# A change to a kernel

A Trainium2 kernel in raw Bass. Each change is traced through the code before it is run; then its result is given, and at the end why.

## The inputs

From the reference program:

~~~python
kernel_name = 'mk_sandwich_d2_jaxref_r8_2c8213'
~~~

The reference program's inputs, by name, type and shape:

~~~text
L0_attn_x: float32 [1, 1024, 256]
L0_attn_w_qkv: float32 [6144, 256]
L0_attn_w_out: float32 [256, 2048]
L0_ffn_W_up: float32 [1024, 256]
L0_ffn_W_gate: float32 [1024, 256]
L0_ffn_W_down: float32 [256, 1024]
L1_attn_Wdq: float32 [64, 256]
L1_attn_Wuq: float32 [256, 64]
L1_attn_Wdkv: float32 [64, 256]
L1_attn_Wuk: float32 [256, 64]
L1_attn_Wuv: float32 [256, 64]
L1_attn_Wo: float32 [256, 256]
L1_ffn_lut: float32 [16]
L1_ffn_gate_idx: int32 [688, 256]
L1_ffn_up_idx: int32 [688, 256]
L1_ffn_down_idx: int32 [256, 688]
~~~

## The kernel

This version passes the check below. Parts that the changes do not touch are left out, as marked.

~~~python
from contextlib import ExitStack
import concourse.bass as bass
from concourse import mybir
F32 = mybir.dt.float32
# ... lines 5 to 10 stand in the diff
P = 128
NT = 8
D = 256
H0 = 16
NU = 2 * H0
NE = 1024
NI = 688
NIP = 768
LN_EPS = 1e-5
# ... lines 20 to 25 stand in the diff
    def mark(self, *key):
        self.n += self.step
        self.at[key] = self.n
        if self.step == 1:
            self.ended[self.by] = (self.sem, self.n)
        return self.sem, self.n
# ... lines 32 to 38 left out
    def wait_ge(self, sem, value):
        if self.passed.get(sem.name, 0) < value:
            self.passed[sem.name] = value
            self.engine.wait_ge(sem, value)
    def each(self, tokens):
        for token in tokens:
            if token is not None:
                self.wait_ge(*token)
def f32(ap):
    return ap.bitcast(F32)
def unit(u):
    if u >= NU - 4:
        return H0 - 2 + u % 2, u % 4 // 2
    return u // 2, u % 2
# ... lines 53 to 58 left out
    todo, done_a, done_b = [], 0.0, 0.0
# ... lines 60 to 71 left out
def order_of_heads():
# ... lines 73 to 75 left out
    for m in range(3):
# ... lines 77 to 80 left out
        prep.append(("threshold", m))
        prep += width[10:11]
        prep += [("ternary", m, c) for c in range(4)]
        del width[0:11]
    prep += width
    prep += [("lut", t, v) for t in range(3, tables) for v in range(16)]
# ... lines 87 to 113 stand in the diff
    ends = {NU - 5: [("qk", z, 0, 0), ("qk", z, 1, 0), ("qk", z, 1, 1)],
            NU - 4: [("v", y, 2), ("v", y, 3), ("qk", y, 0, 1)],
            NU - 3: [("qk", z, 0, 1)], NU - 2: [], NU - 1: [], NU: []}
    for u in range(NU + 1):
        h, half = u // 2, u % 2
        h2 = h - h % 2
        proj = ([("qk", h2 + 1, 0, 0), ("qk", h2 + 1, 1, 0), ("qk", h2 + 1, 1, 1)],
                [("qk", h2 + 1, 0, 1), ("qk", h2 + 2, 1, 0), ("qk", h2 + 2, 1, 1)],
                [("qk", h2 + 2, 0, 0), ("v", h2 + 2, 0), ("v", h2 + 2, 1)],
                [("qk", h2 + 2, 0, 1), ("v", h2 + 2, 2), ("v", h2 + 2, 3)])[u % 4]
        proj = ends.get(u, proj)
        for step in (last if u == NU - 1 else order):
            what, j = step[0], int(step[1])
            if what == "S" and u + 1 < NU:
# ... lines 128 to 138 stand in the diff
            elif what == "O" and u > 0:
                todo.append(("out_proj", u - 1, j))
            elif what == "X" and j < len(proj):
                todo.append(proj[j])
            if step in slots and u > 0 and prep:
                left = len(slots) * (NU - 1 - u) - slots.index(step)
# ... lines 145 to 148 left out
            if u == NU and step in early:
                todo.append(("up_gate", 0, early[step], 0))
        if u + 1 < NU:
            todo.append(("row_inv", u + 1))
        if u % 4 == 1 and h2 + 3 < H0:
# ... lines 154 to 161 stand in the diff
def hidden_steps(f, steps):
    todo, unsplit, early = [], [], {(0, 0, 0), (0, 1, 0), (1, 0, 0), (1, 1, 0)}
    second = False
    for step in steps:
# ... lines 166 to 183 left out
    todo = [("stats", b1, 0, 4, 4), ("values_zero",), ("maxima_zero",), ("hidden", 0, 0), ("hidden", 1, 0)]
# ... lines 185 to 217 left out
        todo = []
# ... lines 219 to 240 left out
        todo = []
# ... lines 242 to 256 left out
    todo = [("down", 0, 2), ("down", 0, 3), ("stats", 2, 0, 4, 2), ("latent", 1, 0)]
# ... lines 258 to 280 left out
    todo = [("hidden", 0, 0)] + norms("norm_out", 3, 4, 4) + [("hidden", 1, 0), ("stats", 3, 1, 4, 2),
            ("stats", 3, 1, 6, 2), ("hidden", 2, 0), ("hidden", 3, 0)] + norms("norm_in", 3, 4, 4)
# ... lines 283 to 288 left out
def build(nc, a, out):
    with ExitStack() as top:
        ended = {}
        def signal(name, by, step=1):
            return Signal(top.enter_context(nc.semaphore(name)), ended, by, step)
        def landing(name):
            return signal(name, "DMA", 16)
        def sbuf(ctx, name, shape, dt=F32):
            return ctx.enter_context(nc.sbuf_tensor(name, shape, dt))
        ps = top.enter_context(nc.psum_tensor("ps", [P, 8, 512], F32))
        X = sbuf(top, "X", [P, NT, D])
        XN = sbuf(top, "XN", [P, NT, D])
        XH = sbuf(top, "XH", [P, 2, 1024], F32R)
        XL = sbuf(top, "XL", [P, 2, 1024], F32R)
        ident = sbuf(top, "ident", [P, P])
# ... lines 304 to 309 left out
        nb = sbuf(top, "nb", [P, 2, NT])
        mhalf = sbuf(top, "mhalf", [P, NT])
        tern = sbuf(top, "tern", [P, 3, 2048], BF16)
        tsc = sbuf(top, "tsc", [P, 16])
        tsum = sbuf(top, "tsum", [P, 12])
        wgu = sbuf(top, "wgu", [P, 4, NI])
# ... lines 316 to 330 stand in the diff
            rinv = sbuf(ctx, "rinv", [P, 8])
            OT = sbuf(ctx, "OT", [P, 3, 256])
            prw = sbuf(ctx, "prw", [P, NI])
            ptm = sbuf(ctx, "ptm", [P, 2, NI])
        QW = [sbuf(top, f"QW{i}", [P, 1024], F32R) for i in range(2)]
        KW = [sbuf(top, f"KW{i}", [P, 1024], F32R) for i in range(2)]
        VW = [sbuf(top, f"VW{i}", [P, 512], F32R) for i in range(2)]
        DW = [[sbuf(top, f"DW{m}{i}", [P, 2, P], F32R) for i in range(2)] for m in range(2)]
        pat = sbuf(top, "pat", [P, 16])
        CS = [sbuf(top, f"CS{m}", [P, 1024], F32R) for m in range(2)]
        VX = sbuf(top, "VX", [P, NT, 512])
        NM = sbuf(top, "NM", [P, 2, NT, P])
# ... lines 343 to 363 left out
        YS = tern[:, 1, :].bitcast(F32)
# ... lines 365 to 370 left out
        OB = ps[:, 7, :]
        YB = ps[:, 6:8, :].rearrange("p a n -> p (a n)")
        SI, HF, HH, HL = zip(ffn0_tiles, ffn1_tiles)
        SCALES = [(tsc[:, 0:1], tsc[:, 1:2], tsc[:, 2:3]), (1.0, 1.0, 1.0)]
# ... lines 375 to 381 left out
        def SB(n):
            return ps[:, 2 * (n % 2):2 * (n % 2) + 2, :].rearrange("p a n -> p (a n)")
# ... lines 384 to 394 left out
        wqk_in, wv_in, wo_in, raw_in = (landing(n) for n in ("wqk_in", "wv_in", "wo_in", "raw_in"))
        index_in = [landing(f"index_in{i}") for i in range(2)]
        l1_in = [landing(f"l1_in{i}") for i in range(8)]
        x_out = landing("x_out")
        half_set = signal("half_set", "POOL")
        bn_stat, bn_mean, ln_var, ln_neg = (signal(n, "DVE") for n in ("bn_stat", "bn_mean", "ln_var", "ln_neg"))
        ln_scale, ln_shift = (signal(n, "POOL") for n in ("ln_scale", "ln_shift"))
        out_normed, in_normed, x_hi = (signal(n, "ACT") for n in ("out_normed", "in_normed", "x_hi"))
# ... lines 403 to 410 stand in the diff
        abs_summed, ones_set, all_summed = signal("abs_summed", "ACT"), signal("ones_set", "POOL"), signal("all_summed", "PE")
        threshold = signal("threshold", "DVE")
        compared, tern_set = signal("compared", "DVE"), signal("tern_set", "POOL")
        picked, lut_added = signal("picked", "DVE"), signal("lut_added", "POOL")
        tern_wide_v, tern_wide_g = signal("tern_wide_v", "DVE"), signal("tern_wide_g", "POOL")
        uped, downed = signal("uped", "PE"), signal("downed", "PE")
# ... lines 417 to 444 left out
        BANK = {}
# ... lines 446 to 454 left out
        def take_work(step, release):
            i = take(step, "work", 3)
            BANK[step] = (i, free_work[i])
            free_work[i] = release
# ... lines 459 to 471 left out
        def mark_norms(what, *at):
# ... lines 473 to 487 left out
            elif what == "norm_in":
                in_normed.mark(*at)
            else:
# ... lines 491 to 496 stand in the diff
        for x in x_in:
            x.mark(0)
        ident_in.mark(0)
        lut_in.mark(0)
        wqk_in.mark(0)
        wv_in.mark(0)
# ... lines 503 to 506 left out
        for step in HEADS:
# ... lines 508 to 510 left out
            if what == "turn_in":
                turn_in_banks(take_work, *at)
            elif what == "split_wqk":
                h, = at
                w_hi.mark("qk", h)
                w_lo.mark("qk", h)
                if h + 1 < H0:
# ... lines 518 to 523 stand in the diff
                    wv_in.mark(h + 2)
            elif what == "split_wo":
                h, = at
                w_hi.mark("o", h)
                w_lo.mark("o", h)
                if h + 1 < H0:
# ... lines 530 to 534 left out
            elif what == "scores":
                i = take(step, "scores", 2)
                BANK[step] = (i, free_scores[i])
                scored.mark(*at)
                maxed.mark(*at)
                free_scores[i] = (exped.sem, exped.n + 1)
            elif what == "exp":
# ... lines 542 to 551 stand in the diff
                o_hi.mark(*at)
                o_lo.mark(*at)
            elif what == "out_proj":
                u, g = at
                h, half = unit(u)
                o_projected.mark(h, half, g)
# ... lines 558 to 599 left out
        def tern_wide(m):
# ... lines 601 to 633 left out
        for step in FFN0:
# ... lines 635 to 675 left out
        for step in LATENT:
# ... lines 677 to 790 left out
        for step in FFN1:
# ... lines 792 to 819 left out
        def _(e):
# ... lines 821 to 825 left out
            e.dma_start(wvr[:, :, :], a["wv"][:, 0, :, :]).then_inc(wv_in.sem, 16)
            e.dma_start(wor[:, :], a["wo"][:, 0, :]).then_inc(wo_in.sem, 16)
            for what, *at in HEADS:
# ... lines 829 to 832 left out
                elif what == "split_wv" and at[0] + 2 < H0:
                    h = at[0]
                    w.wait_ge(*w_lo["v", h])
                    e.dma_start(wvr[:, :, :], a["wv"][:, h // 2 + 1, :, :]).then_inc(wv_in.sem, 16)
                elif what == "split_wo" and at[0] + 1 < H0:
# ... lines 838 to 843 stand in the diff
                        w.wait_ge(*compared[m - 1, 3, 1])
                    e.dma_start(raw[:, 0:2048], a["tern"][:, m, :]).then_inc(raw_in.sem, 16)
            w.each(POINT["heads"].values())
# ... lines 847 to 859 left out
        def _(e):
            w = Waits(e)
            def three(dst, lh, ll, rh, rl, first, last):
                e.matmul(dst, lh, rh, start=first, stop=False)
                e.matmul(dst, lh, rl, start=False, stop=False)
                return e.matmul(dst, ll, rh, start=False, stop=last)
            def turn_in(b, half, bank_of):
                for k in range(2):
                    i, freed = BANK["turn_in", b, half, k]
                    bank = ps[:, bank_of + i, :]
                    w.each([freed, ident_in[0]])
                    for i in range(4):
                        t = 4 * half + i
                        w.wait_ge(*in_normed[b, t])
                        mm = e.transpose(bank[:, i * P:(i + 1) * P], XN[:, t, k * P:(k + 1) * P], ident[:, :])
                    mm.then_inc(x_turned.sem, 1)
            def up_gate(b, f, n, half):
# ... lines 877 to 880 left out
                for o, pairs in up_products(f, n, slice(half * 512, half * 512 + 512)):
                    for i, (l, m, need) in enumerate(pairs):
                        w.wait_ge(*need)
                        mm = e.matmul(ps[:, 2 * r + o, :], l, m, start=i == 0, stop=i == len(pairs) - 1)
                    mm.then_inc(uped.sem, 1)
            def down(f, j):
                i, freed = BANK["down", f, j]
                bank = ps[:, 6 + i, :]
                w.each([freed])
                for i in range(2):
                    ts = slice((2 * j + i) % 4 * P, (2 * j + i) % 4 * P + P)
                    for n in range(NTILE[f]):
                        pairs = down_products(f, n, ts)
                        for q, (l, m, need) in enumerate(pairs):
                            w.wait_ge(*need)
                            w.wait_ge(*h_lo[f, n, j // 2])
                            mm = e.matmul(bank[:, i * 256:i * 256 + 256], l, m, start=n == 0 and q == 0,
                                          stop=n == NTILE[f] - 1 and q == len(pairs) - 1)
                mm.then_inc(downed.sem, 1)
            for step in HEADS:
# ... lines 901 to 903 left out
                elif what == "qk":
# ... lines 905 to 910 left out
                    for k in range(2):
                        mm = three(ps[:, 4 + i, :], wqh[:, b, k, ws], wql[:, b, k, ws], XH[:, k, cs], XL[:, k, cs],
                                   k == 0, k == 1)
                    mm.then_inc(projected.sem, 1)
                elif what == "v":
                    h, j = at
                    i, freed = BANK[step]
                    bank = ps[:, 4 + i, :]
# ... lines 919 to 921 left out
                    for i in range(2):
                        ts = slice((2 * j + i) * P, (2 * j + i + 1) * P)
                        for k in range(2):
                            mm = three(bank[:, i * 256:i * 256 + 256], XH[:, k, ts], XL[:, k, ts],
                                       wvh[:, k, :], wvl[:, k, :], k == 0, k == 1)
                    mm.then_inc(projected.sem, 1)
                elif what == "scores":
# ... lines 929 to 931 left out
                    b, qs = h % 2, slice((4 * half + j) * P, (4 * half + j + 1) * P)
                    w.each([freed])
                    w.wait_ge(*qkv_lo["qk", h, 0, half])
                    w.wait_ge(*qkv_lo["qk", h, 1, 0])
                    w.wait_ge(*qkv_lo["qk", h, 1, 1])
                    for c in range(2):
# ... lines 938 to 961 stand in the diff
                    h, half = unit(u)
                    i, freed = BANK[step]
                    bank = ps[:, 4 + i, :]
                    w.each([freed])
                    w.wait_ge(*w_lo["o", h])
                    w.wait_ge(*o_lo[u])
                    for i in range(2):
                        ts = slice((2 * g + i) * P, (2 * g + i + 1) * P)
                        mm = three(bank[:, i * 256:i * 256 + 256], OH[:, ts], OL[:, ts],
                                   woh[:, h % 2, :], wol[:, h % 2, :], True, True)
                    mm.then_inc(o_projected.sem, 1)
# ... lines 973 to 982 left out
            for step in FFN0:
# ... lines 984 to 990 left out
                elif what == "fold_b":
                    i, freed = BANK[step]
                    w.each([freed, *L1_IN])
                    for k in range(2):
                        mm = e.matmul(ps[0:64, 6 + i, 0:P], wu[:, k, :], wk[:, k, :], start=k == 0, stop=k == 1)
                    mm.then_inc(folded.sem, 1)
# ... lines 997 to 1003 left out
                elif what == "fold_v":
                    i, freed = BANK[step]
                    w.each([freed])
                    for k in range(2):
                        mm = e.matmul(ps[:, 6 + i, :], wv[:, k, :], wo_p[:, k, :], start=k == 0, stop=k == 1)
                    mm.then_inc(folded.sem, 1)
            for step in LATENT:
# ... lines 1011 to 1019 left out
                elif what == "latent":
# ... lines 1021 to 1026 left out
                    for k in range(2):
                        mm = three(ps[:, i, :], DW[m][0][:, k, :], DW[m][1][:, k, :], XH[:, k, cs], XL[:, k, cs],
                                   k == 0, k == 1)
                    mm.then_inc(latent.sem, 1)
                elif what == "values":
# ... lines 1032 to 1036 left out
                    for q in range(2):
                        mm = e.matmul(ps[:, i, :], CS[1][:, t * P:t * P + P], VW[q][:, :], start=q == 0, stop=q == 1)
# ... lines 1039 to 1125 left out
                elif what == "heads_out":
# ... lines 1127 to 1130 left out
                    for n in range(4):
                        t = 4 * half + n
                        mm = e.transpose(ps[:, i, n * P:n * P + P], YS[:, t * P:t * P + P], ident[:, :])
# ... lines 1134 to 1143 left out
        def _(e):
            w = Waits(e)
            def norm_out(b, t):
                w.wait_ge(*ln_shift[b, 0, "tile", t])
                e.activation(XN[:, t, :], XN[:, t, :], ACT.Identity, bias=nb[:, 0, t:t + 1],
                             scale=rs[:, 0, t:t + 1]).then_inc(out_normed.sem, 1)
            def norm_in(b, t):
                w.wait_ge(*ln_shift[b, 1, "tile", t])
                e.activation(XN[:, t, :], X[:, t, :], ACT.Identity, bias=nb[:, 1, t:t + 1],
                             scale=rs[:, 1, t:t + 1]).then_inc(in_normed.sem, 1)
            def turn_in(b, half, bank_of):
                for k in range(2):
                    i = BANK["turn_in", b, half, k][0]
                    w.wait_ge(*x_turned[b, k, half])
                    e.copy(XH[:, k, half * 512:half * 512 + 512], ps[:, bank_of + i, :]).then_inc(x_hi.sem, 1)
            def hidden(f, n, half):
# ... lines 1160 to 1163 left out
                e.activation(SI[f][:, r, :], ps[:, 2 * r, :], ACT.Silu,
                             scale=SCALES[f][0]).then_inc(gate_on.sem, 1)
            def split_hidden(f, n, half):
# ... lines 1167 to 1170 left out
                e.copy(HH[f][:, n, :], HF[f][:, r, :]).then_inc(h_hi.sem, 1)
# ... lines 1172 to 1176 left out
            def silu_table():
                e.activation(tsc[:, 15:16], ident[:, 0:1], ACT.Silu)
            e.dma_start(ident[:, :], a["ident"]).then_inc(ident_in.sem, 16)
            e.dma_start(lut[:, :], a["lut"].rearrange("(a n) -> a n", a=1).broadcast_to([P, 16])).then_inc(lut_in.sem, 16)
            for step in HEADS:
# ... lines 1182 to 1188 left out
                elif what == "split_wqk":
                    h, = at
                    w.wait_ge(*wqk_in[h])
                    if h >= 2:
                        w.wait_ge(*projected["qk", h - 2, 0, 1])
# ... lines 1194 to 1200 stand in the diff
                elif what == "split_wo":
                    h, = at
                    w.wait_ge(*wo_in[h])
                    if h >= 2:
                        w.wait_ge(*o_projected[h - 2, 1, 1])
                    e.copy(woh[:, h % 2, :], wor[:, :]).then_inc(w_hi.sem, 1)
                elif what == "qk":
                    h, which, half = at
                    bank, cs = ps[:, 4 + BANK[step][0], :], slice(half * 512, half * 512 + 512)
                    w.wait_ge(*projected[step])
                    if h >= 2:
                        w.wait_ge(*scored[2 * (h - 2) + 1, 3])
                    e.mul((QH, KH)[which][:, h % 2, cs], bank, (SCALE0, 1.0)[which]).then_inc(qkv_hi.sem, 1)
                elif what == "v":
                    h, j = at
                    bank = ps[:, 4 + BANK[step][0], :].rearrange("p (i n) -> p i n", i=2)
                    w.wait_ge(*projected[step])
                    if h >= 4:
                        w.wait_ge(*attended[2 * (h - 4) + 3, 7])
# ... lines 1220 to 1245 stand in the diff
                    bank = ps[:, 4 + BANK[step][0], :]
                    w.wait_ge(*o_projected[h, half, g])
                    w.wait_ge(*inverted[u])
                    for i in range(2):
                        j = 2 * g + i
                        t, src = 4 * half + j, bank[:, i * 256:i * 256 + 256]
                        r = rinv[:, 4 * (u % 2) + j:4 * (u % 2) + j + 1]
                        if h == 0:
                            w.wait_ge(*x_turned[0, 1, 1])
                            e.mul(XN[:, t, :], src, r).then_inc(o_scaled.sem, 1)
                        else:
                            o, freed = OT_OF[h, t]
                            w.each([freed])
                            e.mul(OT[:, o, :], src, r).then_inc(o_scaled.sem, 1)
                elif what == "abs_sum":
# ... lines 1261 to 1263 left out
                    e.activation(ptm[:, 0, 0:512], raw[:, c * 512:c * 512 + 512], ACT.Abs,
                                 accum_out=tsum[:, 4 * m + c:4 * m + c + 1]).then_inc(abs_summed.sem, 1)
# ... lines 1266 to 1295 left out
            for step in LATENT:
# ... lines 1297 to 1307 left out
                elif what == "latent":
# ... lines 1309 to 1313 left out
                    e.activation(R1[:, r, :], ps[:, BANK[step][0], :], ACT.Identity,
                                 scale=pat[:, 0:1]).then_inc(l1_hi.sem, 1)
                elif what == "values":
                    t, = at
                    src = ps[:, BANK[step][0], :].rearrange("p (h c) -> p h c", h=16)
# ... lines 1319 to 1321 left out
                elif what == "project":
                    p, which, half = at
                    bank = ps[:, BANK[step][0], :]
# ... lines 1325 to 1328 left out
                    e.activation(R1[:, r, :], bank, ACT.Identity, bias=(0.0, pat[:, 6:7])[which],
                                 scale=pat[:, c:c + 1]).then_inc(l1_hi.sem, 1)
# ... lines 1331 to 1378 left out
        def _(e):
            w = Waits(e)
            def stats(b, o, t0, n):
                src, ts = (XN, X)[o], slice(t0, t0 + n)
# ... lines 1383 to 1394 left out
            def turn_in(b, half, bank_of):
                cs = slice(half * 512, half * 512 + 512)
                for k in range(2):
                    i = BANK["turn_in", b, half, k][0]
                    w.wait_ge(*x_hi[b, k, half])
                    e.tensor_tensor(XL[:, k, cs], ps[:, bank_of + i, :], f32(XH[:, k, cs]),
                                    ALU.subtract).then_inc(x_lo.sem, 1)
            def hidden(f, n, half):
# ... lines 1403 to 1407 left out
                e.scalar_tensor_tensor(out=HF[f][:, r, :], in0=ps[:, 2 * r + 1, :], scalar=SCALES[f][1],
                                       in1=SI[f][:, r, :], op0=ALU.mult, op1=ALU.mult).then_inc(h_mul.sem, 1)
            def split_hidden(f, n, half):
# ... lines 1411 to 1414 left out
                e.tensor_tensor(HL[f][:, n, :], HF[f][:, r, :], f32(HH[f][:, n, :]),
                                ALU.subtract).then_inc(h_lo.sem, 1)
            for step in HEADS:
# ... lines 1418 to 1424 left out
                elif what == "qk":
                    h, which, half = at
                    bank, cs = ps[:, 4 + BANK[step][0], :], slice(half * 512, half * 512 + 512)
                    hi, lo = ((QH, QL), (KH, KL))[which]
                    w.wait_ge(*qkv_hi[step])
                    if h >= 2:
                        w.wait_ge(*scored[2 * (h - 2) + 1, 3])
                    e.scalar_tensor_tensor(out=lo[:, h % 2, cs], in0=bank, scalar=(SCALE0, 1.0)[which],
                                           in1=f32(hi[:, h % 2, cs]), op0=ALU.mult,
                                           op1=ALU.subtract).then_inc(qkv_lo.sem, 1)
                elif what == "v":
                    h, j = at
                    b, js = (h // 2) % 2, slice(2 * j, 2 * j + 2)
                    bank = ps[:, 4 + BANK[step][0], :].rearrange("p (i n) -> p i n", i=2)
# ... lines 1439 to 1445 stand in the diff
                    c = 4 * (u % 2) + j
                    w.wait_ge(*scored[u, j])
                    if u >= 2:
                        w.wait_ge(*exped[u - 2, j])
                    e.tensor_reduce(nmax[:, c:c + 1], SB(BANK[step][0]), AX.X, ALU.max,
                                    negate=True).then_inc(maxed.sem, 1)
                elif what == "row_inv":
                    u, = at
                    c = 4 * (u % 2)
                    w.wait_ge(*exped[u, 3])
                    if u >= 2:
# ... lines 1457 to 1476 stand in the diff
                    e.tensor_reduce(tsc[:, 12 + m:13 + m], ps[:, 4 + BANK[step][0], 0:4], AX.X,
                                    ALU.add).then_inc(threshold.sem, 1)
                    w.wait_ge(*threshold[m, 0])
                    e.tensor_scalar(tsc[:, m:m + 1], tsc[:, 12 + m:13 + m], 1.0 / (D * NE), Q_EPS,
                                    ALU.mult, ALU.add).then_inc(threshold.sem, 1)
                    w.wait_ge(*threshold[m, 1])
                    e.tensor_scalar(tsc[:, 4 + m:5 + m], tsc[:, m:m + 1], 0.5, None,
                                    ALU.mult).then_inc(threshold.sem, 1)
                    e.tensor_scalar(tsc[:, 8 + m:9 + m], tsc[:, m:m + 1], -0.5, None,
                                    ALU.mult).then_inc(threshold.sem, 1)
# ... lines 1487 to 1497 left out
                elif what == "lut":
# ... lines 1499 to 1501 left out
                    if v == 0:
# ... lines 1503 to 1507 left out
                        e.tensor_scalar(dst, index_tile(t), 0.0, lut[:, 0:1], ALU.is_equal,
                                        ALU.mult).then_inc(picked.sem, 1)
                    else:
                        w.each([SUMS[step]])
                        e.tensor_scalar(ptm[:, v % 2, 0:n], index_tile(t), float(v), lut[:, v:v + 1], ALU.is_equal,
                                        ALU.mult).then_inc(picked.sem, 1)
# ... lines 1514 to 1542 left out
            for step in LATENT:
# ... lines 1544 to 1579 left out
                elif what == "row_max":
# ... lines 1581 to 1586 left out
                    src = ps[:, BANK[step][0], 0:n]
# ... lines 1588 to 1629 left out
                elif what == "split_dn":
# ... lines 1631 to 1634 left out
                    e.tensor_tensor(DL[n], wdn[:, n, :], f32(DN[n]), ALU.subtract).then_inc(dn_lo.sem, 1)
# ... lines 1636 to 1648 left out
        def _(e):
            w = Waits(e)
            def stats(b, o, t0, n):
# ... lines 1652 to 1654 left out
                if ("stats", b, o, t0, n) in POOL_DONE:
                    w.wait_ge(*POOL_DONE["stats", b, o, t0, n])
# ... lines 1657 to 1659 left out
                e.tensor_tensor(nb[:, o, ts], nm[:, o, ts], rs[:, o, ts], ALU.mult).then_inc(ln_shift.sem, 1)
            def keys_zero(step, i):
# ... lines 1662 to 1664 left out
                w.wait_ge(*POOL_DONE[step])
                for hh in range(2):
                    rows = slice(64 - 64 * hh, 128 - 64 * hh)
                    if hh == 1:
# ... lines 1669 to 1674 stand in the diff
                what, at = step[0], step[1:]
                if what == "stats":
                    stats(*at)
                elif what == "split_wqk":
                    h, = at
# ... lines 1680 to 1687 stand in the diff
                elif what == "split_wo":
                    h, = at
                    w.wait_ge(*w_hi["o", h])
                    e.tensor_tensor(wol[:, h % 2, :], wor[:, :], f32(woh[:, h % 2, :]),
                                    ALU.subtract).then_inc(w_lo.sem, 1)
                elif what == "out_proj":
                    u, g = at
                    h, half = unit(u)
                    for i in range(2):
                        t = 4 * half + 2 * g + i
                        if h > 0:
# ... lines 1699 to 1701 left out
                            e.tensor_tensor(XN[:, t, :], XN[:, t, :], OT[:, OT_OF[h, t][0], :],
                                            ALU.add).then_inc(o_added.sem, 1)
# ... lines 1704 to 1706 left out
                elif what == "ternary":
                    m, c = at
                    w.wait_ge(*compared[m, c, 1])
                    e.tensor_tensor(tern[:, m, c * 512:c * 512 + 512], ptm[:, 1, 0:512], ptm[:, 0, 0:512],
                                    ALU.subtract).then_inc(tern_set.sem, 1)
                elif what == "lut":
# ... lines 1713 to 1718 left out
                    else:
# ... lines 1720 to 1722 left out
                        e.tensor_tensor(dst, dst, ptm[:, v % 2, 0:n], ALU.add).then_inc(lut_added.sem, 1)
# ... lines 1724 to 1869 left out
~~~

## The check

Each version is built for the chip and then run in the instruction-level simulator with its race detector on. The run must end, and the outputs must be finite and agree with the reference within bounds. A version can fail by a data race, a semaphore race, a deadlock, NaN or inf, wrong values, a read of memory that it has not written, or a refusal by the build. The simulator fills memory that was never written with NaN and refuses most reads of bytes that still belong to an earlier tile.

## Change 1, to the kernel above

~~~diff
--- before.py
+++ after.py
@@ -5,6 +5,7 @@
 F32R = mybir.dt.float32r
 I32 = mybir.dt.int32
 BF16 = mybir.dt.bfloat16
+F16 = mybir.dt.float16
 ALU = mybir.AluOpType
 ACT = mybir.ActivationFunctionType
 AX = mybir.AxisListType
@@ -20,6 +21,8 @@
 Q_EPS = 1e-8
 SCALE0 = 128.0 ** -0.5
 NEG = -(2.0 ** 100)
+E_UP = 2.0 ** 15
+NE_RING = 3
 class Signal:
     def __init__(self, sem, ended, by, step=1):
         self.sem, self.ended, self.by, self.step, self.n, self.at = sem, ended, by, step, 0, {}
@@ -87,27 +90,27 @@
     todo = [("stats", 0, 1, 0, 4), ("stats", 0, 1, 4, 4), ("split_wqk", 0)]
     todo += [("norm_in", 0, t) for t in range(4)] + [("turn_in", 0, 0)]
     todo += [("norm_in", 0, t) for t in range(4, 8)] + [("turn_in", 0, 1)]
-    todo += [("split_wv", 0), ("split_wo", 0), ("split_wqk", 1)]
+    todo += [("square_wv", 0), ("norm_wv", 0), ("split_wo", 0), ("split_wqk", 1)]
     todo += [("qk", 0, which, half) for which, half in ((1, 0), (0, 0), (1, 1), (0, 1))]
+    todo += [("turn_norm", 0), ("split_wv", 0)]
     for j in range(4):
-        todo += [("scores", 0, j), ("v", 0, j), ("exp", 0, j)]
-    todo += [("row_inv", 0), ("split_wqk", 2), ("split_wv", 2)]
-    order = ("S0 T0 A6 T1 e0 A7 F0 S1 T2 X0 e1 A0 T3 S2 A1 O0 T4 e2 X1 A2 S3 T5 O1 e3 "
-             "A3 T6 A4 X2 T7 A5").split()
-    last = "T0 A6 T1 A7 F0 T2 A0 T3 O0 A1 T4 O1 A2 T5 A3 T6 A4 T7 A5".split()
+        todo += [("scores", 0, j), ("v", 0, j), ("exp", 0, j), ("split_e", 0, j)]
+    todo += [("row_inv", 0), ("split_wqk", 2), ("square_wv", 2), ("norm_wv", 2)]
+    order = ("S0 A5 e0 A6 S1 h0 A7 F0 e1 X0 h1 S2 A0 e2 X1 O0 h2 S3 A1 A2 e3 O1 X2 h3 A3 A4").split()
+    last = "A5 A6 A7 F0 A0 O0 A1 A2 O1 A3 A4".split()
     slots = ["F0", "A0", "O0", "A2", "A4"]
     out0 = [("norm_out", 1, t) for t in range(4)]
     in0 = [("norm_in", 1, t) for t in range(4)]
     beside = {
-        (NU - 1, "A6"): [("stats", 1, 0, 0, 4)],
-        (NU - 1, "T1"): [("tern_wide", 2)],
-        (NU - 1, "T2"): out0[0:2],
-        (NU - 1, "T3"): out0[2:4],
-        (NU - 1, "O0"): [("stats", 1, 1, 0, 4), ("tern_wide", 0)],
-        (NU - 1, "O1"): in0[0:2],
-        (NU - 1, "A2"): [("tern_wide", 1)],
-        (NU - 1, "T5"): in0[2:4],
-        (NU - 1, "T6"): [("silu_table", 0), ("turn_in", 1, 0)],
+        (NU - 1, "A5"): [("stats", 1, 0, 0, 4)],
+        (NU - 1, "A6"): [("tern_wide", 2)],
+        (NU - 1, "A7"): out0[0:2],
+        (NU - 1, "F0"): out0[2:4],
+        (NU - 1, "A0"): [("stats", 1, 1, 0, 4), ("tern_wide", 0)],
+        (NU - 1, "O0"): in0[0:2],
+        (NU - 1, "A1"): [("tern_wide", 1)],
+        (NU - 1, "A2"): in0[2:4],
+        (NU - 1, "A3"): [("silu_table", 0), ("turn_in", 1, 0)],
     }
     early = {"F0": 0, "O1": 1}
     y, z = H0 - 2, H0 - 1
@@ -128,11 +131,11 @@
                 todo.append(("scores", u + 1, j))
             elif what == "e" and u + 1 < NU:
                 todo.append(("exp", u + 1, j))
-            elif what == "T" and u < NU:
-                todo.append(("turn", u, j))
-            elif what == "A" and j < 6 and u < NU:
+            elif what == "h" and u + 1 < NU:
+                todo.append(("split_e", u + 1, j))
+            elif what == "A" and j < 5 and u < NU:
                 todo.append(("attend", u, j))
-            elif what == "A" and j >= 6 and u > 0:
+            elif what == "A" and j >= 5 and u > 0:
                 todo.append(("attend", u - 1, j))
             elif what == "F" and u > 0:
                 todo.append(("finish", u - 1))
@@ -154,8 +157,12 @@
             todo.append(("split_wqk", h2 + 3))
         if u % 4 == 3 and h2 + 4 < H0:
             todo.append(("split_wqk", h2 + 4))
+        if u % 4 == 3 and h2 + 4 < H0:
+            todo.append(("square_wv", h2 + 4))
         if u % 4 == 0 and u > 0 and h2 + 2 < H0:
-            todo.append(("split_wv", h2 + 2))
+            todo.append(("norm_wv", h2 + 2))
+        if u % 4 == 1 and h2 + 2 < H0:
+            todo += [("turn_norm", h2 + 2), ("split_wv", h2 + 2)]
         if half == 0 and h + 1 < H0:
             todo.append(("split_wo", h + 1))
     return todo + [("reuse", "heads")]
@@ -316,15 +323,20 @@
         wdn = sbuf(top, "wdn", [P, 6, D])
         lut = sbuf(top, "lut", [P, 16])
         with ExitStack() as ctx:
-            VH, VL = (sbuf(ctx, n, [P, 2, NT, 256], F32R) for n in ("VH", "VL"))
+            VH, VL = (sbuf(ctx, n, [P, 2, NT, 256], F16) for n in ("VH", "VL"))
             wqr = sbuf(ctx, "wqr", [P, 2, 256])
             wqh, wql = (sbuf(ctx, n, [P, 2, 2, 256], F32R) for n in ("wqh", "wql"))
             wvr = sbuf(ctx, "wvr", [P, 2, 256])
             wvh, wvl = (sbuf(ctx, n, [P, 2, 256], F32R) for n in ("wvh", "wvl"))
             wor = sbuf(ctx, "wor", [P, 256])
             woh, wol = (sbuf(ctx, n, [P, 2, 256], F32R) for n in ("woh", "wol"))
-            E = sbuf(ctx, "E", [P, 8, 1024])
-            EH, EL = (sbuf(ctx, n, [P, 3, 512], F32R) for n in ("EH", "EL"))
+            wvs = sbuf(ctx, "wvs", [P, 2, 256], F32R)
+            ones = sbuf(ctx, "ones", [P, P], F32R)
+            vp, vs = (sbuf(ctx, n, [P, 256]) for n in ("vp", "vs"))
+            vinv = sbuf(ctx, "vinv", [P, 2, 2])
+            E = sbuf(ctx, "E", [P, NE_RING, 1024])
+            EP = sbuf(ctx, "EP", [P, NE_RING, 2, 1024], F16)
+            ET16 = sbuf(ctx, "ET16", [P, 2, 16, 512], F16)
             OH, OL = (sbuf(ctx, n, [P, 512], F32R) for n in ("OH", "OL"))
             nmax = sbuf(ctx, "nmax", [P, 8])
             rsum = sbuf(ctx, "rsum", [P, 8])
@@ -403,8 +415,12 @@
         x_added, x_lo = (signal(n, "DVE") for n in ("x_added", "x_lo"))
         x_turned = signal("x_turned", "PE")
         w_hi, w_lo = signal("w_hi", "ACT"), signal("w_lo", "POOL")
-        projected, scored, e_turned, attended, o_projected = (
-            signal(n, "PE") for n in ("projected", "scored", "e_turned", "attended", "o_projected"))
+        projected, scored, attended, o_projected = (
+            signal(n, "PE") for n in ("projected", "scored", "attended", "o_projected"))
+        e_turned = [landing(f"e_turned{i}") for i in range(2)]
+        ones_in, v_squared, v_scaled = (signal(n, "POOL") for n in ("ones_in", "v_squared", "v_scaled"))
+        v_normed, norm_turned = signal("v_normed", "PE"), signal("norm_turned", "PE")
+        v_norm, v_power, v_factor, v_unit = (signal(n, "DVE") for n in ("v_norm", "v_power", "v_factor", "v_unit"))
         qkv_hi, exped, e_hi, o_hi, o_scaled = (signal(n, "ACT") for n in ("qkv_hi", "exped", "e_hi", "o_hi", "o_scaled"))
         qkv_lo, maxed, e_lo, o_lo, inverted = (signal(n, "DVE") for n in ("qkv_lo", "maxed", "e_lo", "o_lo", "inverted"))
         o_added = signal("o_added", "POOL")
@@ -491,6 +507,7 @@
                 return False
             return True
         half_set.mark(0)
+        ones_in.mark(0)
         for t in range(2):
             index_in[t].mark(t)
         lut_started = 1
@@ -518,6 +535,7 @@
                     wqk_in.mark(h + 1)
             elif what == "split_wv":
                 h, = at
+                v_scaled.mark(h)
                 w_hi.mark("v", h)
                 w_lo.mark("v", h)
                 if h + 2 < H0:
@@ -542,10 +560,20 @@
                 exped.mark(*at)
             elif what == "row_inv":
                 inverted.mark(*at)
-            elif what == "turn":
-                e_turned.mark(*at)
+            elif what == "split_e":
                 e_hi.mark(*at)
-                take_work(step, e_lo.mark(*at))
+                e_lo.mark(*at)
+                e_turned[at[0] % 2].mark(*at)
+            elif what == "square_wv":
+                v_squared.mark(*at)
+            elif what == "norm_wv":
+                v_normed.mark(*at)
+                take_work(step, v_norm.mark(*at))
+                v_power.mark(*at)
+                v_factor.mark(*at)
+            elif what == "turn_norm":
+                norm_turned.mark(*at)
+                take_work(step, v_unit.mark(*at))
             elif what == "attend":
                 attended.mark(*at)
             elif what == "finish":
@@ -838,6 +866,14 @@
                     h = at[0]
                     w.wait_ge(*w_lo["o", h])
                     e.dma_start(wor[:, :], a["wo"][:, h + 1, :]).then_inc(wo_in.sem, 16)
+                elif what == "split_e":
+                    u, j = at
+                    w.wait_ge(*e_lo[u, j])
+                    if u >= 2:
+                        w.wait_ge(*attended[u - 2, 7])
+                    src = EP[:, (4 * u + j) % NE_RING, :, :].rearrange("p a n -> p (a n)")
+                    e.dma_start(ET16[:, u % 2, :, j * P:j * P + P], src,
+                                transpose=True).then_inc(e_turned[u % 2].sem, 16)
                 elif what == "tern_load":
                     m = at[0]
                     if m > 0:
@@ -938,24 +974,33 @@
                         cs = slice(c * 512, c * 512 + 512)
                         mm = three(SB(i)[:, cs], QH[:, b, qs], QL[:, b, qs], KH[:, b, cs], KL[:, b, cs], True, True)
                     mm.then_inc(scored.sem, 1)
-                elif what == "turn":
-                    u, k = at
+                elif what == "norm_wv":
+                    h, = at
                     i, freed = BANK[step]
                     w.each([freed])
-                    w.wait_ge(*exped[u, 3])
-                    for j in range(4):
-                        mm = e.transpose(ps[:, 4 + i, j * P:j * P + P], E[:, 4 * (u % 2) + j, k * P:k * P + P],
-                                         ident[:, :])
-                    mm.then_inc(e_turned.sem, 1)
+                    w.wait_ge(*ones_in[0])
+                    w.wait_ge(*v_squared[h])
+                    for k in range(2):
+                        mm = e.matmul(ps[:, 4 + i, 0:256], ones[:, :], wvs[:, k, :], start=k == 0, stop=k == 1)
+                    mm.then_inc(v_normed.sem, 1)
+                elif what == "turn_norm":
+                    h, = at
+                    i, freed = BANK[step]
+                    w.each([freed])
+                    w.wait_ge(*v_power[h])
+                    for k in range(2):
+                        mm = e.transpose(ps[:, 4 + i, k * P:k * P + P], vp[:, k * P:k * P + P], ident[:, :])
+                    mm.then_inc(norm_turned.sem, 1)
                 elif what == "attend":
                     u, k = at
                     h = unit(u)[0]
-                    b, vs, r = (h // 2) % 2, slice((h % 2) * P, (h % 2) * P + P), (8 * u + k) % 3
-                    w.wait_ge(*e_lo[u, k])
+                    b, vs_ = (h // 2) % 2, slice((h % 2) * P, (h % 2) * P + P)
+                    w.wait_ge(*e_turned[u % 2][u, 3])
                     w.wait_ge(*qkv_lo["v", h - h % 2, k // 2])
                     if k == 0 and u > 0:
                         w.wait_ge(*o_lo[u - 1])
-                    mm = three(OB, VH[:, b, k, vs], VL[:, b, k, vs], EH[:, r, :], EL[:, r, :], k == 0, k == 7)
+                    mm = three(OB, VH[:, b, k, vs_], VL[:, b, k, vs_], ET16[:, u % 2, k, :], ET16[:, u % 2, 8 + k, :],
+                               k == 0, k == 7)
                     mm.then_inc(attended.sem, 1)
                 elif what == "out_proj":
                     u, g = at
@@ -1194,7 +1239,7 @@
                     e.copy(wqh[:, h % 2, :, :], wqr[:, :, :]).then_inc(w_hi.sem, 1)
                 elif what == "split_wv":
                     h, = at
-                    w.wait_ge(*wv_in[h])
+                    w.wait_ge(*v_scaled[h])
                     if h >= 2:
                         w.wait_ge(*projected["v", h - 2, 3])
                     e.copy(wvh[:, :, :], wvr[:, :, :]).then_inc(w_hi.sem, 1)
@@ -1220,26 +1265,30 @@
                     e.copy(VH[:, (h // 2) % 2, 2 * j:2 * j + 2, :], bank).then_inc(qkv_hi.sem, 1)
                 elif what == "exp":
                     u, j = at
-                    c = 4 * (u % 2) + j
+                    c, n = 4 * (u % 2) + j, 4 * u + j
                     w.wait_ge(*maxed[u, j])
                     if u >= 2:
-                        w.wait_ge(*e_turned[u - 2, 7])
                         w.wait_ge(*inverted[u - 2])
-                    e.activation(E[:, c, :], SB(BANK["scores", u, j][0]), ACT.Exp, bias=nmax[:, c:c + 1], scale=1.0,
-                                 accum_out=rsum[:, c:c + 1]).then_inc(exped.sem, 1)
-                elif what == "turn":
-                    u, k = at
-                    n = 8 * u + k
-                    w.wait_ge(*e_turned[u, k])
-                    if n >= 3:
-                        w.wait_ge(*attended[(n - 3) // 8, (n - 3) % 8])
-                    e.copy(EH[:, n % 3, :], ps[:, 4 + BANK[step][0], :]).then_inc(e_hi.sem, 1)
+                    if n >= NE_RING:
+                        w.wait_ge(*e_lo[(n - NE_RING) // 4, (n - NE_RING) % 4])
+                    e.activation(E[:, n % NE_RING, :], SB(BANK["scores", u, j][0]), ACT.Exp, bias=nmax[:, c:c + 1],
+                                 scale=1.0, accum_out=rsum[:, c:c + 1]).then_inc(exped.sem, 1)
+                elif what == "split_e":
+                    u, j = at
+                    n = 4 * u + j
+                    w.wait_ge(*exped[u, j])
+                    if n >= NE_RING:
+                        old = ((n - NE_RING) // 4, (n - NE_RING) % 4)
+                        w.wait_ge(*e_turned[old[0] % 2][old])
+                    e.mul(EP[:, n % NE_RING, 0, :], E[:, n % NE_RING, :], E_UP).then_inc(e_hi.sem, 1)
                 elif what == "finish":
                     u, = at
                     w.wait_ge(*attended[u, 7])
                     if u >= 1:
                         w.wait_ge(*o_projected[(*unit(u - 1), 1)])
-                    e.copy(OH[:, :], OB).then_inc(o_hi.sem, 1)
+                    h = unit(u)[0]
+                    w.wait_ge(*v_unit[h - h % 2])
+                    e.mul(OH[:, :], OB, vinv[:, h // 2 % 2, h % 2:h % 2 + 1]).then_inc(o_hi.sem, 1)
                 elif what == "out_proj":
                     u, g = at
                     h, half = unit(u)
@@ -1439,7 +1488,7 @@
                     w.wait_ge(*qkv_hi[step])
                     if h >= 4:
                         w.wait_ge(*attended[2 * (h - 4) + 3, 7])
-                    e.tensor_tensor(VL[:, b, js, :], bank, f32(VH[:, b, js, :]),
+                    e.tensor_tensor(VL[:, b, js, :], bank, VH[:, b, js, :],
                                     ALU.subtract).then_inc(qkv_lo.sem, 1)
                 elif what == "scores":
                     u, j = at
@@ -1457,20 +1506,45 @@
                         h, half = unit(u - 2)
                         w.wait_ge(*o_scaled[h, 4 * half + 3])
                     e.reciprocal(rinv[:, c:c + 4], rsum[:, c:c + 4]).then_inc(inverted.sem, 1)
-                elif what == "turn":
-                    u, k = at
-                    n = 8 * u + k
-                    w.wait_ge(*e_hi[u, k])
-                    if n >= 3:
-                        w.wait_ge(*attended[(n - 3) // 8, (n - 3) % 8])
-                    e.tensor_tensor(EL[:, n % 3, :], ps[:, 4 + BANK[step][0], :], f32(EH[:, n % 3, :]),
-                                    ALU.subtract).then_inc(e_lo.sem, 1)
+                elif what == "split_e":
+                    u, j = at
+                    n = 4 * u + j
+                    w.wait_ge(*e_hi[u, j])
+                    e.scalar_tensor_tensor(out=EP[:, n % NE_RING, 1, :], in0=E[:, n % NE_RING, :], scalar=E_UP,
+                                           in1=EP[:, n % NE_RING, 0, :], op0=ALU.mult,
+                                           op1=ALU.subtract).then_inc(e_lo.sem, 1)
+                elif what == "norm_wv":
+                    h, = at
+                    w.wait_ge(*v_normed[h])
+                    if h >= 2:
+                        w.wait_ge(*norm_turned[h - 2])
+                        w.wait_ge(*v_scaled[h - 2])
+                    e.tensor_scalar(vs[:, :], ps[:, 4 + BANK[step][0], 0:256], 2.0 ** -100, None,
+                                    ALU.max).then_inc(v_norm.sem, 1)
+                    w.wait_ge(*v_norm[h])
+                    e.tensor_scalar(vp[:, :].bitcast(I32), vs[:, :].bitcast(I32), 24, 23, ALU.logical_shift_right,
+                                    ALU.logical_shift_left).then_inc(v_power.sem, 1)
+                    w.wait_ge(*v_power[h])
+                    e.tensor_scalar(vs[:, :].bitcast(I32), vp[:, :].bitcast(I32), -1.0, float(201 << 23), ALU.mult,
+                                    ALU.add).then_inc(v_factor.sem, 1)
+                elif what == "turn_norm":
+                    h, = at
+                    b = h // 2 % 2
+                    w.wait_ge(*norm_turned[h])
+                    if h >= 4:
+                        w.wait_ge(*o_hi[2 * (h - 4) + 3])
+                        w.wait_ge(*o_lo[2 * (h - 4) + 3])
+                    e.tensor_scalar(vinv[:, b, :], ps[:, 4 + BANK[step][0], 0:256:128], 2.0 ** 38, None,
+                                    ALU.mult).then_inc(v_unit.sem, 1)
                 elif what == "finish":
                     u, = at
                     w.wait_ge(*o_hi[u])
                     if u >= 1:
                         w.wait_ge(*o_projected[(*unit(u - 1), 1)])
-                    e.tensor_tensor(OL[:, :], OB, f32(OH[:, :]), ALU.subtract).then_inc(o_lo.sem, 1)
+                    h = unit(u)[0]
+                    w.wait_ge(*v_unit[h - h % 2])
+                    e.scalar_tensor_tensor(out=OL[:, :], in0=OB, scalar=vinv[:, h // 2 % 2, h % 2:h % 2 + 1],
+                                           in1=f32(OH[:, :]), op0=ALU.mult, op1=ALU.subtract).then_inc(o_lo.sem, 1)
                 elif what == "threshold":
                     m, = at
                     w.wait_ge(*all_summed[m])
@@ -1669,6 +1743,7 @@
                         w.wait_ge(*zeroed["keys", i, 0])
                     e.memset(f32(KT[i][rows, hh, :]), 0.0).then_inc(zeroed.sem, 1)
             e.memset(mhalf[:, :], -0.5).then_inc(half_set.sem, 1)
+            e.memset(f32(ones[:, :]), 1.0).then_inc(ones_in.sem, 1)
             for t in range(2):
                 e.dma_start(index_tile(t), TABLES[t][1]).then_inc(index_in[t].sem, 16)
             for step in HEADS:
@@ -1680,8 +1755,18 @@
                     w.wait_ge(*w_hi["qk", h])
                     e.tensor_tensor(wql[:, h % 2, :, :], wqr[:, :, :], f32(wqh[:, h % 2, :, :]),
                                     ALU.subtract).then_inc(w_lo.sem, 1)
+                elif what == "square_wv":
+                    h, = at
+                    w.wait_ge(*wv_in[h])
+                    if h >= 2:
+                        w.wait_ge(*v_normed[h - 2])
+                    e.tensor_tensor(wvs[:, :, :], wvr[:, :, :], wvr[:, :, :], ALU.mult).then_inc(v_squared.sem, 1)
                 elif what == "split_wv":
                     h, = at
+                    w.wait_ge(*v_factor[h])
+                    w.wait_ge(*v_squared[h])
+                    factors = vs[:, :].rearrange("p (k n) -> p k n", k=1).broadcast_to([P, 2, 256])
+                    e.tensor_tensor(wvr[:, :, :], wvr[:, :, :], factors, ALU.mult).then_inc(v_scaled.sem, 1)
                     w.wait_ge(*w_hi["v", h])
                     e.tensor_tensor(wvl[:, :, :], wvr[:, :, :], f32(wvh[:, :, :]),
                                     ALU.subtract).then_inc(w_lo.sem, 1)
~~~

### Trace

1. Hunks in the diff's order.
- Constants `F16`, `E_UP`, `NE_RING = 3`.
- `order_of_heads`: turns leave; `split_e`, `square_wv`, `norm_wv` and `turn_norm` enter; `beside` is re-keyed.
- Buffers: VH/VL become F16, E becomes a ring of 3, EH/EL go; `wvs`, `ones`, `vp`, `vs`, `vinv`, `EP` and `ET16` arrive.
- Signals: `e_turned` becomes two DMA landings; new `v_*`, `ones_in` and `norm_turned`.
- Marks: new steps are marked, and work banks are taken by `norm_wv` and `turn_norm`.
- SP: a transposing DMA from EP to ET16.
- PE: norm matmul, norm transpose, and attend from ET16.
- ACT: exp ring, `split_e`, scaled `finish`.
- DVE: VL, `split_e`, `norm_wv`, `turn_norm`, `finish`.
- Pool: ones memset, squares, scaling of `wvr`.

2. Space per partition. Old E 32768 + EH/EL 12288 + VH/VL 32768 = 77824 B. New V 16384 + wvs 2048 + ones 512 + vp/vs 2048 + vinv 16 + E 12288 + EP 12288 + ET16 32768 = 78352 B. Growth is 528 B. The total cannot be formed from the printed lines, and growth is small.

3. Do the integer tricks give the right scale? `vp` is the norm's biased exponent shifted right 24 and left 23, so k·2^23 with k at most 127. Times -1.0 plus 201·2^23 is a small multiple of 2^23, exact in fp32. As floats, vp = 2^(k-127) and vs = 2^(74-k). Then vinv · vs = 2^(k-89+74-k) = 2^-15, which cancels `E_UP`. The worst column norm is about 2^(k-62.5), so scaled it is 2^11.5; a normalised row has norm about 16, giving at most 2^15.5 = 46341, under fp16's 65504. E times 2^15 is at most 32768. No overflow appears.

4. Weight chain, first trips. `square_wv` 0 waits `wv_in[0]`; the norm matmul waits `ones_in` and `v_squared`; DVE waits `v_normed`, then chains `v_norm`, `v_power`, `v_factor`. Pool scales `wvr` after `v_factor`, and ACT copies after `v_scaled`. The reload of `wvr` waits `w_lo["v", h]`, which follows both reads. For h=4, `square_wv` is in trip u=3, `norm_wv` in u=4, `turn_norm` and `split_wv` in u=5, projection v(4) in u=6. `split_wv` 2 sits in u=1, so wv_in[4] is issued before u=3. Overwrites of vs and vp wait `v_scaled[h - 2]` and `norm_turned[h - 2]`; wvs waits `v_normed[h - 2]`. The last, h=14, is split at u=25, before v(14) at u=28. Closed.

5. `vinv[:, b, :]` for h=4 waits `o_hi[3]` and `o_lo[3]`; finish(3) is placed in trip u=4, before `turn_norm` 4 in u=5. Columns 0 and 128 of the transposed bank are the two heads' dims by partition, matching OB. Closed.

6. Is the DMA transpose legal? Source [128, 2048] fp16, destination 16 blocks of 128 by 128 in SBUF, issued from SP. The Trainium skill on DMA asks for HWDGE, a 2-byte dtype, a partition count that is a multiple of 16, and an SBUF destination; all hold. SP alone transposes in the printed lines, so there is one stream. Blocks 0..7 hold the high part and 8..15 the low part, as attend reads them.

7. Can the heads deadlock? In trip u, h0 makes SP wait `attended[u - 1, 7]` (A7 of that trip). PE reaches A7 after S1, whose bank needs only `exped`. ACT's h3 needs the transpose of (u+1, 0), which SP issues once A7 finishes. Exp n needs `e_lo` of n-3, split earlier. No cycle appears.

8. Ring data. E[n % 3] is rewritten after `e_lo` of n-3, which follows `e_hi` of n-3, so both readers are covered. ET16[u % 2] is rewritten after `attended[u - 2, 7]`. EP[n % 3] is rewritten after `w.wait_ge(*e_turned[old[0] % 2][old])`. What exactly does that wait establish?

9. `e_turned` is a landing with step 16 per u parity. Marks on e_turned[0]: (0,0)=16, (0,1)=32, (0,2)=48, (0,3)=64, (2,0)=80. All four transposes of one unit raise the same semaphore. ACT's `split_e` (0,3) has n=3 and old=(0,0), so it waits for 16.

10. Which increments can be in flight then? SP issues (0,0) after `e_lo[0,0]`, (0,1) after `e_lo[0,1]` and (0,2) after `e_lo[0,2]`. It never waits on `e_turned` between them. `split_e` for n=1 and n=2 skips the ring wait because n < 3. So (0,0), (0,1) and (0,2) may all be in flight, and their increments can together carry the semaphore to 16 before (0,0) has landed.

11. Does a shared queue order the increments? The Trainium skill on DMA says completion is not FIFO per issuing engine, and that two in-flight DMAs sharing one semaphore can let a wait for 16·(k+1) pass early. One queue is therefore no closing line. The parity split separates u from u+1 but not j from j+1.

12. Middle trip: u=4, j=3 has n=19 and old n=16=(4,0), with mark 144 on e_turned[0]. Transposes (4,1) and (4,2) are issuable without (4,0) landing, so the wait is ambiguous again. For j=0, old=(u-1,1) with (u-1,2) and (u-1,3) outstanding on the same semaphore. The last unit repeats this. A consequence is ACT overwriting EP while the old transpose reads it.

13. PE's wait is different: `e_turned[u % 2][u, 3]` asks for the full 64·(u//2+1). Unit u+2's transposes wait `attended[u, 7]`, so no later increment can fill it. That consumer is sound.

14. Forecast: numbers, types and cycles hold as far as the printed lines show. The intermediate ring waits on a landing shared by overlapping DMAs are expected to be reported first as a semaphore race, the overwrite of EP being its data-side effect. The remaining doubt is whether the checker treats same-queue completions as ordered.

Verdict before the run: it fails with a semaphore race (chance of passing: 27 in 100).

### Result

The version failed with a semaphore race.

~~~text
SemaphoreRace: Activation (I-5729) waits for semaphore $140 e_turned0 >= 16, which can be met by SP (I-66) (incremented it to 16) and also by SP (I-70) (incremented it to 48): on hardware the wait may pass after either.
~~~

## Trying a fix

Step 10 found it: Activation's wait `e_turned0 >= 16` is `split_e` (0,3) asking for (0,0), whose mark is 16. SP's I-66 raises the count to 16 and I-70, the third transpose, to 48. Each `EP` ring slot needs its own landing.

~~~diff
--- before.py
+++ after.py
@@ -418,5 +418,5 @@
         projected, scored, attended, o_projected = (
             signal(n, "PE") for n in ("projected", "scored", "attended", "o_projected"))
-        e_turned = [landing(f"e_turned{i}") for i in range(2)]
+        e_turned = [landing(f"e_turned{i}") for i in range(NE_RING)]
         ones_in, v_squared, v_scaled = (signal(n, "POOL") for n in ("ones_in", "v_squared", "v_scaled"))
         v_normed, norm_turned = signal("v_normed", "PE"), signal("norm_turned", "PE")
@@ -564,5 +564,5 @@
                 e_hi.mark(*at)
                 e_lo.mark(*at)
-                e_turned[at[0] % 2].mark(*at)
+                e_turned[(4 * at[0] + at[1]) % NE_RING].mark(*at)
             elif what == "square_wv":
                 v_squared.mark(*at)
@@ -874,5 +874,5 @@
                     src = EP[:, (4 * u + j) % NE_RING, :, :].rearrange("p a n -> p (a n)")
                     e.dma_start(ET16[:, u % 2, :, j * P:j * P + P], src,
-                                transpose=True).then_inc(e_turned[u % 2].sem, 16)
+                                transpose=True).then_inc(e_turned[(4 * u + j) % NE_RING].sem, 16)
                 elif what == "tern_load":
                     m = at[0]
@@ -996,5 +996,6 @@
                     h = unit(u)[0]
                     b, vs_ = (h // 2) % 2, slice((h % 2) * P, (h % 2) * P + P)
-                    w.wait_ge(*e_turned[u % 2][u, 3])
+                    for j in range(4 - NE_RING, 4):
+                        w.wait_ge(*e_turned[(4 * u + j) % NE_RING][u, j])
                     w.wait_ge(*qkv_lo["v", h - h % 2, k // 2])
                     if k == 0 and u > 0:
@@ -1280,5 +1281,5 @@
                     if n >= NE_RING:
                         old = ((n - NE_RING) // 4, (n - NE_RING) % 4)
-                        w.wait_ge(*e_turned[old[0] % 2][old])
+                        w.wait_ge(*e_turned[n % NE_RING][old])
                     e.mul(EP[:, n % NE_RING, 0, :], E[:, n % NE_RING, :], E_UP).then_inc(e_hi.sem, 1)
                 elif what == "finish":
~~~

Transpose n is issued after `e_lo` n, hence after ACT's wait for n-3, so one slot's landing never has two transposes in flight. PE waits for (u,1), (u,2) and (u,3), one per landing; (u,3) implies (u,0), and the next increment on each follows the counted ones. SBUF is unchanged and one semaphore is added. The remaining risk is a second fault hidden so far, in the values, the transpose layout or the norm chain. Chance of passing: 80 in 100.

The patched version passed the check.

The run confirms that one landing per ring slot removes the race and that no second fault shows in the check; it was not run on a chip. The patch cures the fault: three transposes can still be in flight, and PE still starts `attend` only after all four of a unit. It gives up nothing but one semaphore. The printed lines show no other place to mend.

## Why change 1 failed

The rule that decides the case comes from the message and from the Trainium skill on DMA: DMAs in flight that share a semaphore can let a wait for the earlier one pass early, since their partial increments add up.

Before the change the turns were TensorE transposes. They complete in program order and each raised `e_turned` by one with `mm.then_inc(e_turned.sem, 1)`, so a count named one finished turn.

A chip could be harmed too, since nothing orders one DMA engine's reads for the old transpose against another engine's increments for a later one, so ACT may overwrite EP while the old transpose still reads it (not run).

The trace in hindsight. The forecast was right, and steps 9 to 11 decided it. Step 12 recounts correctly.

Step 4 is false in "before v(14) at u=28": `ends` replaces the list only from u = 27 on, so v(14, 0) and v(14, 1) come in trip 26, and trip 28 holds v(14, 2) and v(14, 3). The split in trip 25 still precedes them.

The result settles step 14's doubt for this wait: the checker does not treat the increments of these same-queue transposes on one semaphore as ordered. Step 2 could not total space because lines were left out. The patched version passed with step 13's condition kept: PE still asks for every transpose of the unit, now with one wait per landing.

To carry over. When DMAs read a ring, as they do here once the transposes leave PE, count how many can be in flight on one semaphore at each wait that frees a slot of the ring. A wait for the full count of a unit can be sound while a wait for its first transfer, on the same semaphore, is not.
